# A change to a kernel

A Trainium2 kernel in raw Bass. Each change is traced through the code before it is run; then its result is given, and at the end why.

## The inputs

From the reference program:

~~~python
kernel_name = 'mk_macaron_d1_jaxref_r8_fa618f'
_drawn_inputs = setup_inputs
def setup_inputs(seed: int=0):
    np.random.seed(seed)
    _w = jnp.asarray
    def _L0_attn_setup():
        import jax, jax.numpy as jnp
        import numpy as np
        EMBED_DIM = 128
        NUM_HEADS = 16
        HEAD_DIM = EMBED_DIM // NUM_HEADS
        KERNEL_SIZE = 64
        B, L = (2, 256)
        key = jax.random.key(seed)
        ks = jax.random.split(key, 6)
        x = jax.random.normal(ks[0], (B, L, EMBED_DIM), dtype=jnp.float32)
        qkv_w = jax.random.normal(ks[1], (EMBED_DIM, 3 * EMBED_DIM), dtype=jnp.float32) / np.sqrt(EMBED_DIM)
        qkv_b = jnp.zeros((3 * EMBED_DIM,), dtype=jnp.float32)
        out_w = jax.random.normal(ks[2], (EMBED_DIM, EMBED_DIM), dtype=jnp.float32) / np.sqrt(EMBED_DIM)
        out_b = jnp.zeros((EMBED_DIM,), dtype=jnp.float32)
        proj = jax.random.normal(ks[3], (NUM_HEADS, HEAD_DIM, KERNEL_SIZE), dtype=jnp.float32) / np.sqrt(HEAD_DIM)
        return {'x': x, 'qkv_w': qkv_w, 'qkv_b': qkv_b, 'out_w': out_w, 'out_b': out_b, 'proj': proj}
    _L0_attn_in = _L0_attn_setup()
    def _L0_ffn_setup():
        import jax, jax.numpy as jnp
        import numpy as np
        B, S, D, F, E = (8, 128, 128, 512, 8)
        EPS = 1e-05
        key = jax.random.key(seed)
        ks = jax.random.split(key, 4)
        s = 0.02
        return {'input_features': jax.random.normal(ks[0], (B, S, D), jnp.float32), 'centroids': jax.random.normal(ks[1], (E, D), jnp.float32) * 0.1, 'ln_g': jnp.ones((E, D), jnp.float32), 'ln_b': jnp.zeros((E, D), jnp.float32), 'w1': jax.random.normal(ks[2], (E, D, F), jnp.float32) * s, 'b1': jnp.zeros((E, F), jnp.float32), 'w2': jax.random.normal(ks[3], (E, F, D), jnp.float32) * s, 'b2': jnp.zeros((E, D), jnp.float32)}
    _L0_ffn_in = _L0_ffn_setup()
    _d = {'L0_attn_x': _L0_attn_in['x'], 'L0_attn_qkv_w': _L0_attn_in['qkv_w'], 'L0_attn_qkv_b': _L0_attn_in['qkv_b'], 'L0_attn_out_w': _L0_attn_in['out_w'], 'L0_attn_out_b': _L0_attn_in['out_b'], 'L0_attn_proj': _L0_attn_in['proj'], 'L0_ffn_centroids': _L0_ffn_in['centroids'], 'L0_ffn_ln_g': _L0_ffn_in['ln_g'], 'L0_ffn_ln_b': _L0_ffn_in['ln_b'], 'L0_ffn_w1': _L0_ffn_in['w1'], 'L0_ffn_b1': _L0_ffn_in['b1'], 'L0_ffn_w2': _L0_ffn_in['w2'], 'L0_ffn_b2': _L0_ffn_in['b2']}
    _x0 = _d['L0_attn_x']
    _d['L0_attn_x'] = jax.random.normal(jax.random.fold_in(jax.random.key(seed), 1), (2, 1024, 128), dtype=_x0.dtype)
    del _x0
    return _d
def setup_inputs(seed=0):
    import zlib
    import numpy as np
    out = dict(_drawn_inputs(seed))
    spreads = {'L0_attn_qkv_b': (0.0, 0.1),
     'L0_attn_out_b': (0.0, 0.1),
     'L0_ffn_ln_g': (1.0, 0.6),
     'L0_ffn_ln_b': (0.0, 2.0),
     'L0_ffn_b1': (0.0, 0.558),
     'L0_ffn_b2': (0.0, 0.1)}
    factors = {}
    for name, (base, spread) in spreads.items():
        noise = np.random.default_rng([zlib.crc32(name.encode()), seed]).standard_normal(out[name].shape)
        drawn = base * np.exp(spread * noise) if base else spread * noise
        out[name] = jnp.asarray(drawn.astype(out[name].dtype))
    for name, factor in factors.items():
        out[name] = (out[name] * factor).astype(out[name].dtype)
    return out
~~~

## The kernel

This version passes the check below. Parts that the changes do not touch are left out, as marked.

~~~python
from contextlib import ExitStack
import concourse.bass as bass
from concourse import mybir
# ... lines 4 to 9 stand in the diff
LN_EPS = 1e-5
DEN_EPS = 1e-6
class FfnSignals:
    def __init__(self, sem, n):
        self.stats1 = sem(f"stats1_{n}")
        self.aggr1 = sem(f"aggr1_{n}")
# ... lines 16 to 26 stand in the diff
        self.gate = sem(f"gate_{n}")
        self.route = sem(f"route_{n}")
# ... lines 29 to 38 stand in the diff
        self.relu_act = sem(f"relu_act_{n}")
        self.relu_dve = sem(f"relu_dve_{n}")
        self.down = sem(f"down_{n}")
        self.rows_out = sem(f"rows_out_{n}")
        self.mixed = sem(f"mixed_{n}")
# ... lines 44 to 49 stand in the diff
    E, _, F = w1.shape
# ... lines 51 to 71 stand in the diff
            return ctx.enter_context(nc.sbuf_tensor(name, shape, dt))
        def sem(name):
            return ctx.enter_context(nc.semaphore(name))
        psum = ctx.enter_context(nc.psum_tensor("psum", [P, 8, 512], F32))
        ident = sb("ident", [P, P])
# ... lines 77 to 88 stand in the diff
        qkv_sb = sb("qkv_sb", [P, 3 * D])
        v_bias = sb("v_bias", [P, D])
        outw_sb = sb("outw_sb", [P, D])
        out_bias = sb("out_bias", [P, D])
        proj_sb = sb("proj_sb", [P, M])
        proj_wide = sb("proj_wide", [P, H, M])
        w_turned = sb("w_turned", [P, 2, P])
        w_feat = sb("w_feat", [P, 2, H * M])
        b_feat = sb("b_feat", [P, PAIRS, 2])
        x = sb("x", [P, NT + NB, D])
        f = sb("f", [P, NT, D])
        xn = sb("xn", [P, NT, D])
# ... lines 101 to 111 stand in the diff
        alpha = sb("alpha", [P, NT])
        is_best = sb("is_best", [P, NT, E])
        ranked = sb("ranked", [P, NT, E])
        best_rank = sb("best_rank", [P, NT])
        onehot = sb("onehot", [P, E, NT])
        n_e = sb("n_e", [P, E])
        over = sb("over", [P, E, NT])
# ... lines 119 to 124 left out
        offset = sb("offset", [P, E, NT])
        rank_at = sb("rank_at", [P, E, NT])
# ... lines 127 to 132 stand in the diff
        owner = sb("owner", [P, NS + 1], I32)
        rows_in = sb("rows_in", [P, 4, D])
        rec = sb("rec", [P, 4, REC])
        lnT = sb("lnT", [P, 2, P])
        hid = sb("hid", [P, 2, FC, P])
        rows_out = sb("rows_out", [P, 4, D])
        xa = sb("xa", [P, NB, D])
        xaT = sb("xaT", [P, NB, P])
        qT = sb("qT", [P, PAIRS, NB * P])
        kT = sb("kT", [P, PAIRS, NB * P])
        f_turned = qT[:, :, :].rearrange("p r t -> p (r t)")[:, 0:NT * P].rearrange("p (t q) -> p t q", q=P)
        v_raw = sb("v_raw", [P, NB, D])
        v_pair = sb("v_pair", [P, GROUPS, NB, PAIRS, 32])
# ... lines 146 to 151 stand in the diff
        heads_out = sb("heads_out", [P, PAIRS, 2, HD])
        heads_T = sb("heads_T", [P, P])
        proj_out = sb("proj_out", [P, D])
        stateT = sb("stateT", [P, 2, P])
        state = sb("state", [P, PAIRS, 32])
        x_loaded = [sem(f"x_loaded{q}") for q in range(NT // NB)]
# ... lines 158 to 165 stand in the diff
        cols_ready = sem("cols_ready")
        records_ready = sem("records_ready")
        wide_ready = sem("wide_ready")
        w_turned_psum = sem("w_turned_psum")
        w_turned_sb = sem("w_turned_sb")
# ... lines 171 to 177 stand in the diff
        wide_done = sem("wide_done")
# ... lines 179 to 198 left out
        def ring(o):
            return (1 + o) % 4
        def ring_value(i, o):
            return i * 4 + (12 + 16 * ((o + 1) // 4))
        def early(i, o, n):
            return isinstance(i, int) and i + o < n
        LOOP_FROM, LOOP_TO = 5, NS - 2
# ... lines 206 to 213 left out
        def _(sp):
            for q in range(NT // NB):
# ... lines 216 to 250 stand in the diff
                        sp.dma_start(out.rearrange("b (t p) d -> p (b t) d", p=P)[:, q * NB:(q + 1) * NB, :],
                                     x[:, q * NB:(q + 1) * NB, :]).then_inc(out_stored, 16)
# ... lines 253 to 259 stand in the diff
            nc.gpsimd.memset(eps_col[:, :], LN_EPS).then_inc(filled, 1)
            pool.wait_ge(filled, 6)
            nc.gpsimd.affine_select(out=ident[:, :], in_=ident[:, :], compare_op=ALU.not_equal, fill=1.0, base=0,
                                    pattern=[[-1, P]], channel_multiplier=1).then_inc(consts, 1)
            nc.gpsimd.affine_select(out=before[:, :], in_=before[:, :], compare_op=ALU.is_gt, fill=0.0, base=0,
                                    pattern=[[1, P]], channel_multiplier=-1).then_inc(consts, 1)
            nc.gpsimd.affine_select(out=causal[:, :], in_=causal[:, :], compare_op=ALU.is_ge, fill=0.0, base=0,
                                    pattern=[[1, P]], channel_multiplier=-1).then_inc(consts, 1)
            nc.gpsimd.iota(first_rank[:, :], pattern=[[-1, E]], base=E, channel_multiplier=0,
                           allow_small_or_imprecise_dtypes=True).then_inc(consts, 1)
            nc.gpsimd.iota(tile_edges[:, :], pattern=[[P, NT]], base=0, channel_multiplier=0,
# ... lines 271 to 279 stand in the diff
            nc.gpsimd.memset(v_pair[:, :, :, :, :], 0.0).then_inc(filled, 1)
# ... lines 281 to 287 left out
            nc.gpsimd.tensor_copy(records[:, :, B1:B1 + FC],
                                  cols[:, R_B1:R_B1 + E * FC].rearrange("p (e c) -> p e c", c=FC)
                                  ).then_inc(records_ready, 1)
# ... lines 291 to 294 left out
            for n in range(2):
                s = ffn[n]
                if n == 1:
                    with pool.Fori(0, B) as b:
                        for g in range(GROUPS):
# ... lines 300 to 302 left out
                            for k in range(NB):
                                nc.gpsimd.tensor_tensor(
                                    v_pair[:, g, k, :, 0:18].rearrange("p r (a d) -> p r a d", a=2)[:, :, :, 0:HD],
                                    src[:, k], bias, ALU.add).then_inc(v_ready, 1)
                                flat = v_head[:, g, k, :, :, :].rearrange("p r a w -> p r (a w)")
# ... lines 308 to 346 stand in the diff
                          ).then_inc(small_loaded, 16)
# ... lines 348 to 352 left out
            act.dma_start(records[:, :, W1:W1 + F], w1.rearrange("e d f -> d e f")).then_inc(experts_loaded, 16)
            act.dma_start(qkv_sb[:, :], qkv_w).then_inc(attn_loaded, 16)
            act.dma_start(proj_sb[:, :], proj.rearrange("h d m -> (h d) m")).then_inc(attn_loaded, 16)
            for c in range(FC):
                act.dma_start(records[:, :, W2 + c * D:W2 + (c + 1) * D],
                              w2[:, c * P:(c + 1) * P, :].rearrange("e p d -> p e d")).then_inc(experts_loaded, 16)
            act.dma_start(records[:, :, B2:B2 + D],
                          b2.rearrange("(o e) d -> o e d", o=1).broadcast_to([P, E, D])).then_inc(experts_loaded, 16)
            act.dma_start(v_bias[:, :], qkv_b.rearrange("(a d) -> a d", d=D)[2:3, :].broadcast_to([P, D])
                          ).then_inc(attn_loaded, 16)
            act.dma_start(outw_sb[:, :], out_w).then_inc(attn_loaded, 16)
            act.dma_start(out_bias[:, :], out_b.rearrange("(a d) -> a d", a=1).broadcast_to([P, D])
                          ).then_inc(attn_loaded, 16)
            def deviation(out_ap, var_ap, signal):
                nc.scalar.activation(out_ap, var_ap, ACT.Sqrt, bias=eps_col[:, 0:1]).then_inc(signal, 1)
            def blocks(q):
                return slice(q * NB, (q + 1) * NB)
# ... lines 370 to 395 stand in the diff
                    act.wait_ge(s.up, 2 * (i + o) + 1)
                    for c in range(FC // 2):
                        nc.scalar.activation(hid[:, par, c, :], psum[:, 4 + 2 * par, c * P:(c + 1) * P], ACT.Relu,
                                             bias=rec[:, ring(o), B1 + c:B1 + c + 1]).then_inc(s.relu_act, 1)
# ... lines 400 to 414 stand in the diff
                with act.Fori(LOOP_FROM, LOOP_TO - 3, 4) as i:
                    for o in range(4):
                        fetch(i, o + 2)
# ... lines 418 to 422 left out
                act.wait_ge(a_aggr, AGGR)
                deviation(dev[:, 0:NB], mv1[:, 1, 0:NB], a_dev)
                act.wait_ge(wide_done, 1)
                nc.scalar.activation(xaT[:, :, :], psum[:, 0, :], ACT.Copy).then_inc(wide_read, 1)
# ... lines 427 to 467 left out
        def _(pe):
# ... lines 469 to 473 left out
            for n in range(2):
                s = ffn[n]
                for q in range(NT // NB + 1):
                    if q < NT // NB:
                        pe.wait_ge(s.norm1, NB * (q + 1))
                        if q >= 2:
                            pe.wait_ge(s.f_turned_sb, q - 1)
                        for t in range(NB):
                            last = turn(q % 2, t * P, f[:, q * NB + t, :])
                        last.then_inc(s.f_turned, 1)
                    if q > 0:
# ... lines 485 to 487 left out
                        for t in range((q - 1) * NB, q * NB):
                            last = nc.tensor.matmul(psum[:, 2, t * E:(t + 1) * E], f_turned[:, t, :],
# ... lines 490 to 495 stand in the diff
                    last.then_inc(w_turned_psum, 1)
                    pe.wait_ge(w_turned_sb, 1)
                    pe.wait_ge(wide_ready, 1)
                    wide_flat = proj_wide[:, :, :].rearrange("p h m -> p (h m)")
                    for j in range(4):
                        nc.tensor.matmul(psum[:, 4 + j, :], w_turned[:, j // 2, :],
                                         wide_flat[:, (j % 2) * 512:(j % 2 + 1) * 512], start=True, stop=True
                                         ).then_inc(w_feat_psum, 1)
                    for r in range(PAIRS):
# ... lines 505 to 517 stand in the diff
                def up(i, o, par):
                    pe.wait_ge(s.inputs, i + (o + 1))
                    for c in range(FC):
                        last = nc.tensor.matmul(psum[:, 4 + 2 * par + c // 2, (c % 2) * P:(c % 2 + 1) * P],
                                                rec[:, ring(o), W1 + c * P:W1 + (c + 1) * P], lnT[:, par, :],
                                                start=True, stop=True)
                        if c % 2:
                            last.then_inc(s.up, 1)
                def down(i, o, par):
                    pe.wait_ge(s.relu_act, 2 * (i + o) + 2)
                    pe.wait_ge(s.relu_dve, 2 * (i + o) + 2)
                    for c in range(FC):
                        last = nc.tensor.matmul(psum[:, 2 + par, 0:D], hid[:, par, c, :],
                                                rec[:, ring(o), W2 + c * D:W2 + (c + 1) * D],
                                                start=(c == 0), stop=(c == FC - 1))
                    last.then_inc(s.down, 1)
                def tile_step(i, o):
                    up(i, o, (1 + o) % 2)
                    if not (isinstance(i, int) and i + o == NS - 1):
# ... lines 537 to 543 stand in the diff
                for o in range(-1, 4):
                    tile_step(1, o)
                with pe.Fori(LOOP_FROM, LOOP_TO - 3, 4) as i:
# ... lines 547 to 554 left out
                for t in range(NB):
                    last = turn(0, t * P, xa[:, t, :])
                last.then_inc(wide_done, 1)
                def values(b, g):
                    pe.wait_ge(wide_read, wide(b, g, 0))
                    for k in range(NB):
                        last = nc.tensor.matmul(psum[:, 1, k * P:(k + 1) * P], xaT[:, k, :], qkv_sb[:, 2 * D:3 * D],
# ... lines 562 to 570 left out
                def score(g, k, half):
                    at = slice(k * P, (k + 1) * P)
# ... lines 573 to 677 left out
        def _(dve):
            def norm_stats(tiles, source, stats_to, mv, stats_signal, aggr_signal, blocks_before):
                for k, t in enumerate(tiles):
                    nc.vector.bn_stats(stats_to[:, t, :], source(k)).then_inc(stats_signal, 1)
                q = slice(tiles[0], tiles[0] + NB)
                steps = blocks_before * AGGR
                dve.wait_ge(stats_signal, (blocks_before + 1) * NB)
                nc.vector.tensor_tensor(halves[:, 0, :], stats_to[:, q, 1], stats_to[:, q, 4], ALU.add
                                        ).then_inc(aggr_signal, 1)
                nc.vector.tensor_tensor(halves[:, 1, :], stats_to[:, q, 1], stats_to[:, q, 4], ALU.subtract
                                        ).then_inc(aggr_signal, 1)
                nc.vector.tensor_tensor(halves[:, 2, :], stats_to[:, q, 2], stats_to[:, q, 5], ALU.add
                                        ).then_inc(aggr_signal, 1)
                dve.wait_ge(aggr_signal, steps + 3)
                nc.vector.scalar_tensor_tensor(out=halves[:, 3, :], in0=halves[:, 1, :], scalar=0.25,
                                               in1=halves[:, 1, :], op0=ALU.mult, op1=ALU.mult
                                               ).then_inc(aggr_signal, 1)
                nc.vector.tensor_scalar(mv[:, 0, q], halves[:, 0, :], 0.5, None, ALU.mult).then_inc(aggr_signal, 1)
                dve.wait_ge(aggr_signal, steps + 5)
                nc.vector.scalar_tensor_tensor(out=mv[:, 1, q], in0=halves[:, 2, :], scalar=1.0 / D,
                                               in1=halves[:, 3, :], op0=ALU.mult, op1=ALU.add
                                               ).then_inc(aggr_signal, 1)
            def norm_apply(tiles, source, dest, mv, dev_, rstd_, dev_signal, rstd_signal, norm_signal, blocks_before):
                dve.wait_ge(dev_signal, blocks_before + 1)
                nc.vector.reciprocal(rstd_[:, tiles[0]:tiles[0] + NB], dev_[:, tiles[0]:tiles[0] + NB]
                                     ).then_inc(rstd_signal, 1)
                dve.wait_ge(rstd_signal, blocks_before + 1)
                for k, t in enumerate(tiles):
                    nc.vector.tensor_scalar(dest(k), source(k), mv[:, 0, t:t + 1], rstd_[:, t:t + 1],
                                            ALU.subtract, ALU.mult).then_inc(norm_signal, 1)
            for n in range(2):
# ... lines 709 to 748 stand in the diff
                link(nc.vector.tensor_tensor(ranked[:, :, :], is_best[:, :, :], over_first(first_rank[:, :], NT), ALU.mult))
# ... lines 750 to 759 stand in the diff
                tot3 = tot.rearrange("p (e t) -> p e t", t=NT)
                pre3 = psum[:, 3, 0:E * NT].rearrange("p (e t) -> p e t", t=NT)
                link(nc.vector.reduce_sum(n_e[:, :], tot3, AX_X))
                link(nc.vector.tensor_tensor(over[:, :, :], over_t(n_e[:, :], NT), over_first(tile_edges[:, :], E), ALU.is_gt))
# ... lines 764 to 767 left out
                link(nc.vector.tensor_tensor(start_e[:, :], tiles_upto[:, :], tiles_e[:, :], ALU.subtract))
                link(nc.vector.scalar_tensor_tensor(out=shift_e[:, :], in0=start_e[:, :], scalar=float(P),
                                                    in1=run_excl[:, :, 0], op0=ALU.mult, op1=ALU.subtract))
                link(nc.vector.tensor_tensor(offset[:, :, :], run_excl[:, :, :], over_t(shift_e[:, :], NT), ALU.add))
# ... lines 772 to 785 stand in the diff
                    dve.wait_ge(s.up, 2 * (i + o) + 2)
                    for c in range(FC // 2, FC):
                        nc.vector.tensor_scalar(hid[:, par, c, :], psum[:, 5 + 2 * par, (c - 2) * P:(c - 1) * P],
                                                rec[:, ring(o), B1 + c:B1 + c + 1], 0.0, ALU.add, ALU.max
                                                ).then_inc(s.relu_dve, 1)
                def result(i, o, par):
                    dve.wait_ge(s.down, i + (o + 1))
                    if not early(i, o, 4):
                        dve.wait_ge(s.rows_stored[ring(o)], ring_value(i, o - 4))
                    nc.vector.tensor_tensor(rows_out[:, ring(o), :], psum[:, 2 + par, 0:D],
                                            rec[:, ring(o), B2:B2 + D], ALU.add).then_inc(s.rows_out, 1)
# ... lines 797 to 808 left out
                for o in range(2):
                    tile_step(LOOP_TO, o)
# ... lines 811 to 817 stand in the diff
                    nc.vector.scalar_tensor_tensor(out=x[:, t, :], in0=mix[:, t, :], scalar=0.5,
                                                   in1=x[:, t, :], op0=ALU.mult, op1=ALU.add).then_inc(s.result, 1)
                if n == 1:
# ... lines 821 to 827 stand in the diff
                def mask(b, c, quad):
                    dve.wait_ge(scored, b * (4 * CHUNKS) + (4 * c + quad + 1))
                    nc.vector.tensor_tensor(scores[:, c % 2, quad, :, :],
                                            psum[:, 2 + quad, :].rearrange("p (r t) -> p r t", t=P),
                                            over_first(causal[:, :], NB), ALU.mult).then_inc(masked, 1)
                ctx4 = psum[:, 6, 0:2 * P].rearrange("p (r w) -> p r w", w=32)[:, :, 0:18].rearrange(
                    "p r (a w) -> p r a w", a=2)
                def divide(b, c):
                    dve.wait_ge(o_turned, b * CHUNKS + (c + 1))
                    nc.vector.tensor_scalar(den[:, :, :].unsqueeze(3), ctx4[:, :, :, HD:HD + 1], DEN_EPS, None,
                                            ALU.add).then_inc(den_ready, 1)
# ... lines 839 to 859 left out
                def add_out(b, c):
# ... lines 861 to 866 left out
                    at = bass.ds(b * CHUNKS + c, 1)
                    nc.vector.tensor_tensor(x[:, at, :], x[:, at, :], proj_out[:, :].unsqueeze(1), ALU.add
                                            ).then_inc(residual, 1)
                with dve.Fori(0, B) as b:
                    nc.vector.memset(state[:, :, :], 0.0).then_inc(state_ready, 1)
                    for g in range(GROUPS):
# ... lines 873 to 879 left out
                            mask(b, NB * g, quad)
# ... lines 881 to 891 stand in the diff
                                mask(b, c + 1, 1)
# ... lines 893 to 920 left out
~~~

## The check

Each version is built for the chip and then run in the instruction-level simulator with its race detector on. The run must end, and the outputs must be finite and agree with the reference within bounds. A version can fail by a data race, a semaphore race, a deadlock, NaN or inf, wrong values, a read of memory that it has not written, or a refusal by the build. The simulator fills memory that was never written with NaN and refuses most reads of bytes that still belong to an earlier tile.

## Change 1, to the kernel above

~~~diff
--- before.py
+++ after.py
@@ -4,6 +4,7 @@
 P = 128
 F32 = mybir.dt.float32
 I32 = mybir.dt.int32
+BF16 = mybir.dt.bfloat16
 ALU = mybir.AluOpType
 ACT = mybir.ActivationFunctionType
 AX_X = mybir.AxisListType.X
@@ -16,11 +17,11 @@
         self.dev1 = sem(f"dev1_{n}")
         self.rstd1 = sem(f"rstd1_{n}")
         self.norm1 = sem(f"norm1_{n}")
-        self.stats2 = sem(f"stats2_{n}")
-        self.aggr2 = sem(f"aggr2_{n}")
+        self.var2 = sem(f"var2_{n}")
         self.dev2 = sem(f"dev2_{n}")
         self.rstd2 = sem(f"rstd2_{n}")
         self.norm2 = sem(f"norm2_{n}")
+        self.xn_stored = sem(f"xn_stored_{n}")
         self.f_turned = sem(f"f_turned_{n}")
         self.f_turned_sb = sem(f"f_turned_sb_{n}")
         self.affinity = sem(f"affinity_{n}")
@@ -29,10 +30,11 @@
         self.onehot = sem(f"onehot_{n}")
         self.counts = sem(f"counts_{n}")
         self.table = sem(f"table_{n}")
-        self.positions = sem(f"positions_{n}")
-        self.scattered = sem(f"scattered_{n}")
+        self.place_hot = sem(f"place_hot_{n}")
+        self.inverse = sem(f"inverse_{n}")
+        self.sources = sem(f"sources_{n}")
+        self.targets = sem(f"targets_{n}")
         self.weights = sem(f"weights_{n}")
-        self.vectors = sem(f"vectors_{n}")
         self.rows_turned = sem(f"rows_turned_{n}")
         self.inputs = sem(f"inputs_{n}")
         self.up = sem(f"up_{n}")
@@ -44,6 +46,7 @@
         self.result = sem(f"result_{n}")
         self.rows_loaded = [sem(f"rows_loaded{r}_{n}") for r in range(4)]
         self.rows_stored = [sem(f"rows_stored{r}_{n}") for r in range(4)]
+        self.mix_loaded = [sem(f"mix_loaded{q}_{n}") for q in range(4)]
 def macaron_block(nc, x_in, qkv_w, qkv_b, out_w, out_b, proj, centroids, ln_g, ln_b, w1, b1, w2, b2, out):
     B, L, D = x_in.shape
     H, HD, M = proj.shape
@@ -51,21 +54,19 @@
     NT = B * L // P
     FC = F // P
     NS = (B * L + E * (P - 1)) // P
-    SPARE = 2
     NB = 4
     PAIRS = H // 2
     CHUNKS = L // P
     GROUPS = CHUNKS // NB
     assert D == P and F == 4 * P and H * HD == P and 2 * M == P and B * L % P == 0 and GROUPS == 2 and PAIRS == 8
     assert NS % 4 == 3
-    ZERO_DMAS = (NS + SPARE) // 5
-    assert ZERO_DMAS * 5 == NS + SPARE
+    assert NT // NB == 4
     AGGR = 6
     W1, W2, B2, B1, GG, BB = 0, F, F + FC * P, F + FC * P + D, F + FC * P + D + FC, F + FC * P + D + FC + 1
     REC = BB + 1
     R_B1, R_G, R_B, R_C, R_QB, NR = 0, E * FC, E * FC + E, E * FC + 2 * E, E * FC + 3 * E, E * FC + 3 * E + 2
-    sorted_in = nc.dram_tensor("sorted_in", [(NS + SPARE) * P, D], F32, kind="Internal").ap()
-    sorted_out = nc.dram_tensor("sorted_out", [NS * P, D], F32, kind="Internal").ap()
+    xn_rows = nc.dram_tensor("xn_rows", [NT * P, D], F32, kind="Internal").ap()
+    ffn_rows = nc.dram_tensor("ffn_rows", [(NT + NS) * P, D], F32, kind="Internal").ap()
     ctx = ExitStack()
     with ctx:
         def sb(name, shape, dt=F32):
@@ -77,12 +78,14 @@
         before = sb("before", [P, P])
         causal = sb("causal", [P, P])
         ones = sb("ones", [P, P])
-        zero_rows = sb("zero_rows", [P, 5 * D])
         head_block = sb("head_block", [P, H])
         first_rank = sb("first_rank", [P, E])
         tile_edges = sb("tile_edges", [P, NT])
         slots = sb("slots", [P, NS + 1])
         eps_col = sb("eps_col", [P, 1])
+        places = sb("places", [P, P])
+        partition = sb("partition", [P, 1])
+        spare_row = sb("spare_row", [P, NS + 1])
         rows = sb("rows", [NR, P])
         cols = sb("cols", [P, NR])
         records = sb("records", [P, E, REC])
@@ -101,11 +104,10 @@
         mix = xn
         stats = sb("stats", [P, NT, 6])
         mv1 = sb("mv1", [P, 2, NT])
-        mv2 = sb("mv2", [P, 2, NT])
         halves = sb("halves", [P, 4, NB])
         dev = sb("dev", [P, NT])
         rstd = sb("rstd", [P, NT])
-        stats_b = sb("stats_b", [P, NT, 6])
+        var_b = sb("var_b", [P, 2, NT])
         dev_b = sb("dev_b", [P, NT])
         rstd_b = sb("rstd_b", [P, NT])
         best = sb("best", [P, NT])
@@ -127,6 +129,14 @@
         chosen_at = sb("chosen_at", [P, E, NT])
         pos_f = sb("pos_f", [P, NT])
         pos = sb("pos", [P, NT], I32)
+        tile_place = sb("tile_place", [P, 2, NT], I32)
+        tile_place_f = sb("tile_place_f", [P, 2, NT])
+        token_f = sb("token_f", [P, NS + 1])
+        source = sb("source", [P, NS + 1], I32)
+        taken_row = sb("taken_row", [P, NS + 1])
+        empty_row = sb("empty_row", [P, NS + 1])
+        target_f = sb("target_f", [P, NS + 1])
+        target = sb("target", [P, NS + 1], I32)
         passed = sb("passed", [P, NS + 1, E])
         owner_f = sb("owner_f", [P, NS + 1])
         owner_at = sb("owner_at", [P, NS + 1])
@@ -146,6 +156,9 @@
         v_head = sb("v_head", [P, GROUPS, NB, PAIRS, 2, 32])
         k_rows = sb("k_rows", [P, PAIRS, P])
         scores = sb("scores", [P, 2, 4, NB, P])
+        hot = scores[:, :, :, :, :].rearrange("p a b c d -> p (a b c d)").bitcast(BF16)
+        place_hot = hot[:, 0:NT * P].rearrange("p (t k) -> p t k", k=P)
+        tile_hot = hot[:, NT * P:NT * (P + 3 * (NS + 1))].rearrange("p (t a s) -> p t a s", a=3, s=NS + 1)
         o_sb = sb("o_sb", [P, 2, P])
         den = sb("den", [P, PAIRS, 2])
         inv_den = sb("inv_den", [P, PAIRS, 2])
@@ -158,8 +171,6 @@
         small_loaded = sem("small_loaded")
         attn_loaded = sem("attn_loaded")
         experts_loaded = sem("experts_loaded")
-        zeros_ready = sem("zeros_ready")
-        zeroed = sem("zeroed")
         filled = sem("filled")
         consts = sem("consts")
         cols_psum = sem("cols_psum")
@@ -171,7 +182,6 @@
         w_feat_psum = sem("w_feat_psum")
         w_feat_sb = sem("w_feat_sb")
         b_feat_psum = sem("b_feat_psum")
-        gathered = [sem(f"gathered{t}") for t in range(NT)]
         out_stored = sem("out_stored")
         ffn = [FfnSignals(sem, n) for n in range(2)]
         a_stats, a_aggr, a_dev, a_rstd, a_norm = (sem(f"a_{s}") for s in ("stats", "aggr", "dev", "rstd", "norm"))
@@ -216,35 +226,18 @@
                 sp.dma_start(x[:, q * NB:(q + 1) * NB, :],
                              x_in.rearrange("b (t p) d -> p (b t) d", p=P)[:, q * NB:(q + 1) * NB, :]
                              ).then_inc(x_loaded[q], 16)
-            sp.wait_ge(zeros_ready, 1)
-            for q in range(ZERO_DMAS):
-                sp.dma_start(sorted_in.rearrange("(t p) d -> p t d", p=P)[:, 5 * q:5 * q + 5, :],
-                             zero_rows[:, :].rearrange("p (t d) -> p t d", d=D)).then_inc(zeroed, 16)
             for n in range(2):
                 s = ffn[n]
-                def load(i, o):
-                    if not early(i, o, 4):
-                        sp.wait_ge(s.rows_turned, i + (o - 3))
-                    sp.dma_start(rows_in[:, ring(o), :], sorted_in[bass.ds((i + o) * P, P), :]
-                                 ).then_inc(s.rows_loaded[ring(o)], 16)
-                def store(i, o):
-                    sp.wait_ge(s.rows_out, i + (o + 1))
-                    sp.dma_start(sorted_out[bass.ds((i + o) * P, P), :], rows_out[:, ring(o), :]
-                                 ).then_inc(s.rows_stored[ring(o)], 16)
-                sp.wait_ge(s.scattered, 16 * NT)
-                for o in range(-1, 3):
-                    load(1, o)
-                for o in range(-1, 4):
-                    load(1, o + 4)
-                    store(1, o)
-                with sp.Fori(LOOP_FROM, LOOP_TO - 3, 4) as i:
-                    for o in range(4):
-                        load(i, o + 4)
-                        store(i, o)
-                for o in range(2):
-                    store(LOOP_TO, o)
-                for o in (2, 3):
-                    sp.wait_ge(s.rows_loaded[ring(o)], ring_value(LOOP_TO, o))
+                for q in range(NT // NB):
+                    sp.wait_ge(s.norm2, NB * (q + 1))
+                    sp.dma_start(xn_rows.rearrange("(t p) d -> p t d", p=P)[:, q * NB:(q + 1) * NB, :],
+                                 xn[:, q * NB:(q + 1) * NB, :]).then_inc(s.xn_stored, 16)
+                for o in range(-2, 2):
+                    sp.wait_ge(s.rows_stored[ring(o)], ring_value(LOOP_TO, o))
+                for q in range(NT // NB):
+                    sp.dma_start(mix[:, q * NB:(q + 1) * NB, :],
+                                 ffn_rows.rearrange("(t p) d -> p t d", p=P)[:, q * NB:(q + 1) * NB, :]
+                                 ).then_inc(s.mix_loaded[q], 16)
                 if n == 1:
                     for q in range(NT // NB):
                         sp.wait_ge(s.result, NB * (q + 1))
@@ -253,7 +246,6 @@
                     sp.wait_ge(out_stored, 16 * (NT // NB))
         @block.gpsimd
         def _(pool):
-            nc.gpsimd.memset(zero_rows[:, :], 0.0).then_inc(zeros_ready, 1)
             fills = [(ident, 0.0), (before, 1.0), (causal, 1.0), (ones, 1.0), (head_block, 1.0)]
             for n, (t, value) in enumerate(fills):
                 nc.gpsimd.memset(t[:, :], value).then_inc(filled, 1)
@@ -271,9 +263,15 @@
                            allow_small_or_imprecise_dtypes=True).then_inc(consts, 1)
             nc.gpsimd.iota(slots[:, :], pattern=[[1, NS + 1]], base=0, channel_multiplier=0,
                            allow_small_or_imprecise_dtypes=True).then_inc(consts, 1)
+            nc.gpsimd.iota(places[:, :], pattern=[[1, P]], base=0, channel_multiplier=0,
+                           allow_small_or_imprecise_dtypes=True).then_inc(consts, 1)
+            nc.gpsimd.iota(partition[:, :], pattern=[[0, 1]], base=0, channel_multiplier=1,
+                           allow_small_or_imprecise_dtypes=True).then_inc(consts, 1)
+            nc.gpsimd.iota(spare_row[:, :], pattern=[[P, NS + 1]], base=NT * P, channel_multiplier=1,
+                           allow_small_or_imprecise_dtypes=True).then_inc(consts, 1)
             nc.gpsimd.affine_select(out=head_block[:, :], in_=head_block[:, :], compare_op=ALU.is_ge, fill=0.0,
                                     base=0, pattern=[[-HD, H]], channel_multiplier=1).then_inc(consts, 1)
-            pool.wait_ge(consts, 7)
+            pool.wait_ge(consts, 10)
             nc.gpsimd.affine_select(out=head_block[:, :], in_=head_block[:, :], compare_op=ALU.is_ge, fill=0.0,
                                     base=HD - 1, pattern=[[HD, H]], channel_multiplier=-1).then_inc(consts, 1)
             nc.gpsimd.memset(x[:, NT:NT + NB, :], 0.0).then_inc(filled, 1)
@@ -308,39 +306,25 @@
                                 for a in range(2):
                                     nc.gpsimd.tensor_tensor(flat[:, :, 41 * a:41 * a + HD], src[:, k, :, a, :],
                                                             bias[:, :, a, :], ALU.add).then_inc(v_ready, 1)
-                if n == 0:
-                    pool.wait_ge(zeroed, 16 * ZERO_DMAS)
-                pool.wait_ge(s.positions, 1)
-                pool.wait_ge(s.norm2, NT)
-                for t in range(NT):
-                    pool.indirect_dma_start(
-                        out=sorted_in[:, :], out_offset=bass.IndirectOffsetOnAxis(ap=pos[:, t:t + 1], axis=0),
-                        in_=xn[:, t, :], in_offset=None).then_inc(s.scattered, 16)
-                if n == 0:
-                    pool.wait_ge(experts_loaded, 16 * (2 + FC))
-                    pool.wait_ge(records_ready, 3)
-                pool.wait_ge(s.table, 1)
-                def fetch(i, o):
-                    at = pool.value_load(owner[0:1, bass.ds(i + o, 1)], min_val=0, max_val=(E - 1) * REC)
-                    if not early(i, o, 4):
-                        pool.wait_ge(s.rows_out, i + (o - 3))
-                    pool.wait_ge(s.weights, i + (o + 1))
-                    flat = records[:, :, :].rearrange("p e r -> p (e r)")[:, B2:]
-                    nc.gpsimd.tensor_copy(rec[:, ring(o), B2:REC], flat[:, bass.ds(at, REC - B2)]
-                                          ).then_inc(s.vectors, 1)
-                for o in range(-1, 4):
-                    fetch(1, o)
-                with pool.Fori(LOOP_FROM, LOOP_TO - 3, 4) as i:
-                    for o in range(4):
-                        fetch(i, o)
-                for o in range(2):
-                    fetch(LOOP_TO, o)
-                for o in range(-2, 2):
-                    pool.wait_ge(s.rows_stored[ring(o)], ring_value(LOOP_TO, o))
-                for t in range(NT):
-                    pool.indirect_dma_start(
-                        out=mix[:, t, :], out_offset=None, in_=sorted_out[:, :],
-                        in_offset=bass.IndirectOffsetOnAxis(ap=pos[:, t:t + 1], axis=0)).then_inc(gathered[t], 16)
+                pool.wait_ge(s.xn_stored, 16 * (NT // NB))
+                pool.wait_ge(s.sources, 1)
+                AHEAD = 3
+                for j in range(-AHEAD, NS):
+                    m = j + AHEAD
+                    if m < NS:
+                        if m >= 4:
+                            pool.wait_ge(s.rows_turned, m - 3)
+                        pool.indirect_dma_start(
+                            out=rows_in[:, m % 4, :], out_offset=None, in_=xn_rows[:, :],
+                            in_offset=bass.IndirectOffsetOnAxis(ap=source[:, m:m + 1], axis=0)
+                            ).then_inc(s.rows_loaded[m % 4], 16)
+                    if j == 0:
+                        pool.wait_ge(s.targets, 1)
+                    if j >= 0:
+                        pool.wait_ge(s.rows_out, j + 1)
+                        pool.indirect_dma_start(
+                            out=ffn_rows[:, :], out_offset=bass.IndirectOffsetOnAxis(ap=target[:, j:j + 1], axis=0),
+                            in_=rows_out[:, j % 4, :], in_offset=None).then_inc(s.rows_stored[j % 4], 16)
         @block.scalar
         def _(act):
             act.dma_start(rows[R_B1:R_B1 + E * FC, :], b1.rearrange("e (c p) -> (e c) p", p=P)
@@ -370,26 +354,21 @@
             act.wait_ge(filled, 6)
             for n in range(2):
                 s = ffn[n]
-                for step in range(NT // NB + 2):
+                for step in range(NT // NB + 1):
                     if step < NT // NB:
                         act.wait_ge(s.aggr1, AGGR * (step + 1))
                         deviation(dev[:, blocks(step)], mv1[:, 1, blocks(step)], s.dev1)
                     q = step - 1
-                    if 0 <= q < NT // NB:
+                    if q >= 0:
                         act.wait_ge(s.f_turned, q + 1)
                         nc.scalar.activation(f_turned[:, blocks(q), :], psum[:, q % 2, :], ACT.Copy
                                              ).then_inc(s.f_turned_sb, 1)
-                        act.wait_ge(s.aggr2, AGGR * (q + 1))
-                        deviation(dev_b[:, blocks(q)], mv2[:, 1, blocks(q)], s.dev2)
-                if n == 0:
-                    act.wait_ge(w_turned_psum, 1)
-                    nc.scalar.activation(w_turned[:, :, :], psum[:, 4, 0:2 * P], ACT.Copy).then_inc(w_turned_sb, 1)
-                    for j in range(4):
-                        act.wait_ge(w_feat_psum, j + 1)
-                        nc.scalar.activation(w_feat[:, j // 2, (j % 2) * 512:(j % 2 + 1) * 512],
-                                             psum[:, 4 + j, :], ACT.Copy).then_inc(w_feat_sb, 1)
-                    act.wait_ge(b_feat_psum, 1)
-                    nc.scalar.activation(b_feat[:, :, :], psum[:, 1, 0:2 * PAIRS], ACT.Copy).then_inc(w_feat_sb, 1)
+                act.wait_ge(s.var2, 2)
+                deviation(dev_b[:, :], var_b[:, 1, :], s.dev2)
+                act.wait_ge(s.rstd2, 1)
+                for t in range(NT):
+                    nc.scalar.activation(xn[:, t, :], f[:, t, :], ACT.Copy, scale=rstd_b[:, t:t + 1]
+                                         ).then_inc(s.norm2, 1)
                 act.wait_ge(s.route, 1)
                 nc.scalar.activation(alpha[:, :], best[:, :], ACT.Sigmoid).then_inc(s.gate, 1)
                 def relu(i, o, par):
@@ -400,15 +379,25 @@
                 def fetch(i, o):
                     at = act.value_load(owner[0:1, bass.ds(i + o, 1)], min_val=0, max_val=(E - 1) * REC)
                     if not early(i, o, 4):
-                        act.wait_ge(s.down, i + (o - 3))
+                        act.wait_ge(s.rows_out, i + (o - 3))
                     flat = records[:, :, :].rearrange("p e r -> p (e r)")
-                    nc.scalar.activation(rec[:, ring(o), W1:B2], flat[:, bass.ds(at, B2 - W1)], ACT.Copy
+                    nc.scalar.activation(rec[:, ring(o), :], flat[:, bass.ds(at, REC)], ACT.Copy
                                          ).then_inc(s.weights, 1)
                 if n == 0:
                     act.wait_ge(experts_loaded, 16 * (2 + FC))
+                    act.wait_ge(records_ready, 3)
                 act.wait_ge(s.table, 1)
                 for o in range(-1, 1):
                     fetch(1, o)
+                if n == 0:
+                    act.wait_ge(w_turned_psum, 1)
+                    nc.scalar.activation(w_turned[:, :, :], psum[:, 4, 0:2 * P], ACT.Copy).then_inc(w_turned_sb, 1)
+                    for j in range(4):
+                        act.wait_ge(w_feat_psum, j + 1)
+                        nc.scalar.activation(w_feat[:, j // 2, (j % 2) * 512:(j % 2 + 1) * 512],
+                                             psum[:, 4 + j, :], ACT.Copy).then_inc(w_feat_sb, 1)
+                    act.wait_ge(b_feat_psum, 1)
+                    nc.scalar.activation(b_feat[:, :, :], psum[:, 1, 0:2 * PAIRS], ACT.Copy).then_inc(w_feat_sb, 1)
                 for o in range(-1, 4):
                     fetch(1, o + 2)
                     relu(1, o, (1 + o) % 2)
@@ -490,6 +479,20 @@
                                                     cols[:, R_C:R_C + E], start=True, stop=True)
                 last.then_inc(s.affinity, 1)
                 if n == 0:
+                    pe.wait_ge(consts, 11)
+                pe.wait_ge(s.onehot, 1)
+                hot = onehot[:, :, :].rearrange("p e t -> p (e t)")
+                nc.tensor.matmul(psum[:, 3, 0:E * NT], before[:, :], hot, start=True, stop=True)
+                nc.tensor.matmul(psum[:, 3, E * NT:2 * E * NT], ones[:, :], hot, start=True, stop=True
+                                 ).then_inc(s.counts, 1)
+                for q in range(NT // NB):
+                    pe.wait_ge(s.place_hot, q + 1)
+                    for t in range(q * NB, (q + 1) * NB):
+                        last = nc.tensor.matmul(psum[:, 2, 0:3 * (NS + 1)], place_hot[:, t, :],
+                                                tile_hot[:, t, :, :].rearrange("p a s -> p (a s)"),
+                                                start=(t == 0), stop=(t == NT - 1))
+                last.then_inc(s.inverse, 1)
+                if n == 0:
                     pe.wait_ge(attn_loaded, 80)
                     for a in range(2):
                         last = turn(4, a * P, qkv_sb[:, a * D:(a + 1) * D])
@@ -505,13 +508,6 @@
                         last = nc.tensor.matmul(psum[:, 1, 2 * r:2 * r + 2], wide_flat[:, r * P:(r + 1) * P],
                                                 cols[:, R_QB:R_QB + 2], start=True, stop=True)
                     last.then_inc(b_feat_psum, 1)
-                if n == 0:
-                    pe.wait_ge(consts, 8)
-                pe.wait_ge(s.onehot, 1)
-                hot = onehot[:, :, :].rearrange("p e t -> p (e t)")
-                nc.tensor.matmul(psum[:, 3, 0:E * NT], before[:, :], hot, start=True, stop=True)
-                nc.tensor.matmul(psum[:, 3, E * NT:2 * E * NT], ones[:, :], hot, start=True, stop=True
-                                 ).then_inc(s.counts, 1)
                 def turn_rows(i, o, par):
                     pe.wait_ge(s.rows_loaded[ring(o)], ring_value(i, o))
                     turn(par, 0, rows_in[:, ring(o), :]).then_inc(s.rows_turned, 1)
@@ -537,7 +533,7 @@
                         turn_rows(i, o + 1, o % 2)
                     if not early(i, o, 1):
                         down(i, o - 1, o % 2)
-                pe.wait_ge(s.positions, 1)
+                pe.wait_ge(s.targets, 1)
                 if n == 0:
                     pe.wait_ge(w_feat_sb, 5)
                 turn_rows(1, -1, 0)
@@ -709,40 +705,38 @@
                 s = ffn[n]
                 if n == 1:
                     dve.wait_ge(residual, NT)
-                for step in range(NT // NB + 2):
+                for step in range(NT // NB + 1):
                     if step < NT // NB:
                         q = step
-                        ts_ = list(range(q * NB, (q + 1) * NB))
                         if n == 0:
                             dve.wait_ge(x_loaded[q], 16)
-                        norm_stats(ts_, lambda k: x[:, q * NB + k, :], stats, mv1, s.stats1, s.aggr1, q)
+                        norm_stats(list(range(q * NB, (q + 1) * NB)), lambda k: x[:, q * NB + k, :], stats, mv1,
+                                   s.stats1, s.aggr1, q)
                     if n == 0 and step == 0:
                         dve.wait_ge(cols_psum, 1)
                         nc.vector.tensor_copy(cols[:, :], psum[:, 3, 0:NR]).then_inc(cols_ready, 1)
                     q = step - 1
-                    if 0 <= q < NT // NB:
-                        ts_ = list(range(q * NB, (q + 1) * NB))
-                        norm_apply(ts_, lambda k: x[:, q * NB + k, :], lambda k: f[:, q * NB + k, :], mv1, dev, rstd,
-                                   s.dev1, s.rstd1, s.norm1, q)
-                        dve.wait_ge(s.norm1, NB * (q + 1))
-                        norm_stats(ts_, lambda k: f[:, q * NB + k, :], stats_b, mv2, s.stats2, s.aggr2, q)
-                    q = step - 2
-                    if 0 <= q < NT // NB:
-                        ts_ = list(range(q * NB, (q + 1) * NB))
-                        norm_apply(ts_, lambda k: f[:, q * NB + k, :], lambda k: xn[:, q * NB + k, :], mv2, dev_b,
-                                   rstd_b, s.dev2, s.rstd2, s.norm2, q)
+                    if q >= 0:
+                        norm_apply(list(range(q * NB, (q + 1) * NB)), lambda k: x[:, q * NB + k, :],
+                                   lambda k: f[:, q * NB + k, :], mv1, dev, rstd, s.dev1, s.rstd1, s.norm1, q)
+                dve.wait_ge(s.rstd1, NT // NB)
+                nc.vector.tensor_tensor(var_b[:, 0, :], mv1[:, 1, :], rstd[:, :], ALU.mult).then_inc(s.var2, 1)
+                dve.wait_ge(s.var2, 1)
+                nc.vector.tensor_tensor(var_b[:, 1, :], var_b[:, 0, :], rstd[:, :], ALU.mult).then_inc(s.var2, 1)
                 route = [0]
-                def link(ins):
-                    route[0] += 1
+                def link(ins, count=1):
+                    route[0] += count
                     ins.then_inc(s.route, 1)
                     dve.wait_ge(s.route, route[0])
                 def over_t(ap, width):
                     return ap.unsqueeze(2).broadcast_to([P, ap.shape[1], width])
                 def over_first(ap, count):
                     return ap.unsqueeze(1).broadcast_to([P, count, ap.shape[1]])
+                dve.wait_ge(s.dev2, 1)
+                nc.vector.reciprocal(rstd_b[:, :], dev_b[:, :]).then_inc(s.rstd2, 1)
                 dve.wait_ge(s.affinity, 1)
                 if n == 0:
-                    dve.wait_ge(consts, 8)
+                    dve.wait_ge(consts, 11)
                 aff = psum[:, 2, 0:NT * E].rearrange("p (t e) -> p t e", e=E)
                 link(nc.vector.reduce_max(best[:, :], aff, AX_X))
                 link(nc.vector.tensor_tensor(is_best[:, :, :], aff, over_t(best[:, :], E), ALU.is_ge))
@@ -750,10 +744,6 @@
                 link(nc.vector.reduce_max(best_rank[:, :], ranked[:, :, :], AX_X))
                 nc.vector.tensor_tensor(onehot[:, :, :].rearrange("p e t -> p t e"), ranked[:, :, :],
                                         over_t(best_rank[:, :], E), ALU.is_equal).then_inc(s.onehot, 1)
-                if n == 0:
-                    dve.wait_ge(attn_loaded, 80)
-                    nc.vector.tensor_tensor(proj_wide[:, :, :], over_first(proj_sb[:, :], H),
-                                            over_t(head_block[:, :], M), ALU.mult).then_inc(wide_ready, 1)
                 dve.wait_ge(s.counts, 1)
                 dve.wait_ge(s.onehot, 1)
                 tot = psum[:, 3, E * NT:2 * E * NT]
@@ -772,14 +762,41 @@
                 link(nc.vector.tensor_tensor(rank_at[:, :, :], pre3, offset[:, :, :], ALU.add))
                 link(nc.vector.tensor_tensor(chosen_at[:, :, :], rank_at[:, :, :], onehot[:, :, :], ALU.mult))
                 link(nc.vector.reduce_sum(pos_f[:, :], chosen_at[:, :, :].rearrange("p e t -> p t e"), AX_X))
-                nc.vector.tensor_copy(pos[:, :], pos_f[:, :]).then_inc(s.positions, 1)
+                link(nc.vector.tensor_copy(pos[:, :], pos_f[:, :]))
+                nc.vector.tensor_scalar(tile_place[:, 0, :], pos[:, :], P.bit_length() - 1, None,
+                                        ALU.logical_shift_right).then_inc(s.route, 1)
+                link(nc.vector.tensor_scalar(tile_place[:, 1, :], pos[:, :], P - 1, None, ALU.bitwise_and), 2)
+                link(nc.vector.tensor_copy(tile_place_f[:, :, :], tile_place[:, :, :]))
+                link(nc.vector.tensor_tensor(tile_hot[:, :, 0, :], over_t(tile_place_f[:, 0, :], NS + 1),
+                                             over_first(slots[:, :], NT), ALU.is_equal))
+                nc.vector.tensor_scalar(tile_hot[:, :, 1, :], tile_hot[:, :, 0, :], partition[:, 0:1], None,
+                                        ALU.mult)
+                nc.vector.tensor_tensor(tile_hot[:, :, 2, :], tile_hot[:, :, 0, :],
+                                        over_t(places[:, 0:NT], NS + 1), ALU.mult)
+                for q in range(NT // NB):
+                    nc.vector.tensor_tensor(place_hot[:, q * NB:(q + 1) * NB, :], over_first(places[:, :], NB),
+                                            over_t(tile_place_f[:, 1, q * NB:(q + 1) * NB], P), ALU.is_equal
+                                            ).then_inc(s.place_hot, 1)
                 link(nc.vector.tensor_tensor(passed[:, :, :], over_t(slots[:, :], E), over_first(tiles_upto[:, :], NS + 1), ALU.is_ge))
                 link(nc.vector.reduce_sum(owner_f[:, :], passed[:, :, :], AX_X))
                 link(nc.vector.tensor_scalar(owner_at[:, :], owner_f[:, :], float(E - 1), float(REC), ALU.min, ALU.mult))
                 nc.vector.tensor_copy(owner[:, :], owner_at[:, :]).then_inc(s.table, 1)
+                if n == 0:
+                    dve.wait_ge(attn_loaded, 80)
+                    nc.vector.tensor_tensor(proj_wide[:, :, :], over_first(proj_sb[:, :], H),
+                                            over_t(head_block[:, :], M), ALU.mult).then_inc(wide_ready, 1)
+                dve.wait_ge(s.inverse, 1)
+                inv = psum[:, 2, 0:3 * (NS + 1)].rearrange("p (a s) -> p a s", a=3)
+                link(nc.vector.tensor_tensor(taken_row[:, :], inv[:, 0, :], spare_row[:, :], ALU.mult))
+                link(nc.vector.tensor_tensor(empty_row[:, :], spare_row[:, :], taken_row[:, :], ALU.subtract))
+                link(nc.vector.tensor_scalar(token_f[:, :], inv[:, 2, :], float(P), None, ALU.mult))
+                link(nc.vector.tensor_tensor(token_f[:, :], inv[:, 1, :], token_f[:, :], ALU.add))
+                nc.vector.tensor_copy(source[:, :], token_f[:, :]).then_inc(s.sources, 1)
+                link(nc.vector.tensor_tensor(target_f[:, :], token_f[:, :], empty_row[:, :], ALU.add))
+                nc.vector.tensor_copy(target[:, :], target_f[:, :]).then_inc(s.targets, 1)
                 def scaled(i, o, par):
                     dve.wait_ge(s.rows_turned, i + (o + 1))
-                    dve.wait_ge(s.vectors, i + (o + 1))
+                    dve.wait_ge(s.weights, i + (o + 1))
                     nc.vector.tensor_scalar(lnT[:, par, :], psum[:, par, 0:P], rec[:, ring(o), GG:GG + 1],
                                             rec[:, ring(o), BB:BB + 1], ALU.mult, ALU.add).then_inc(s.inputs, 1)
                 def relu(i, o, par):
@@ -811,7 +828,8 @@
                 result(LOOP_TO, 1, 0)
                 dve.wait_ge(s.gate, 1)
                 for t in range(NT):
-                    dve.wait_ge(gathered[t], 16 * (n + 1))
+                    if t % NB == 0:
+                        dve.wait_ge(s.mix_loaded[t // NB], 16)
                     nc.vector.scalar_tensor_tensor(out=mix[:, t, :], in0=mix[:, t, :], scalar=alpha[:, t:t + 1],
                                                    in1=f[:, t, :], op0=ALU.mult, op1=ALU.add).then_inc(s.mixed, 1)
                     dve.wait_ge(s.mixed, t + 1)
@@ -821,7 +839,7 @@
                     continue
                 dve.wait_ge(s.result, NT)
                 dve.wait_ge(filled, 9)
-                dve.wait_ge(consts, 8)
+                dve.wait_ge(consts, 11)
                 norm_stats(list(range(NB)), lambda k: x[:, k, :], stats, mv1, a_stats, a_aggr, 0)
                 norm_apply(list(range(NB)), lambda k: x[:, k, :], lambda k: xa[:, k, :], mv1, dev, rstd,
                            a_dev, a_rstd, a_norm, 0)
@@ -881,11 +899,11 @@
                         blocks = b * GROUPS + (g + 1)
                         for k in range(NB):
                             c = NB * g + k
-                            source = lambda j: x[:, bass.ds(blocks * NB + j, 1), :].squeeze(1)
+                            next_x = lambda j: x[:, bass.ds(blocks * NB + j, 1), :].squeeze(1)
                             if k == 0:
-                                norm_stats(list(range(NB)), source, stats, mv1, a_stats, a_aggr, blocks)
+                                norm_stats(list(range(NB)), next_x, stats, mv1, a_stats, a_aggr, blocks)
                             if k == 1:
-                                norm_apply(list(range(NB)), source, lambda j: xa[:, j, :], mv1, dev, rstd,
+                                norm_apply(list(range(NB)), next_x, lambda j: xa[:, j, :], mv1, dev, rstd,
                                            a_dev, a_rstd, a_norm, blocks)
                             if k < NB - 1:
                                 mask(b, c + 1, 0)
~~~

### Trace

1. Inventory, in diff order.
- Dtype and signals: BF16. `stats2`, `aggr2`, `positions`, `scattered`, `vectors` go; `var2`, `xn_stored`, `place_hot`, `inverse`, `sources`, `targets`, `mix_loaded[4]` come.
- Constants and DRAM: `SPARE` and the zero DMAs go; `xn_rows` has 2048 rows, `ffn_rows` (16+23)*128.
- SBUF: `zero_rows`, `mv2`, `stats_b` go; `places`, `partition`, `spare_row`, `var_b`, index tables come; `place_hot` and `tile_hot` alias `scores` as bf16.
- SP: stores `xn`, waits for all result stores, loads `mix`.
- Pool: three more iotas, `consts` 8 to 11, row gathers and scatters; its `fetch` goes.
- ACT: one `dev2`, sixteen scaled copies to `xn`, full-record `fetch`, w_feat block moved down.
- PE: counts moved earlier, inverse matmul in bank 2, wait on `targets`.
- DVE: analytic second variance, one-hots, inverse decoding, `weights` and `mix_loaded` waits, a lambda renamed.

2. Sizes. NT=16, NS=(2048+1016)//128=23, which keeps `NS % 4 == 3`. `scores` holds 4096 fp32 = 8192 bf16 per partition. `place_hot` takes 2048 and `tile_hot` 16*72=1152, ending at 3200. Semaphores: +5 in each of two sets, minus `zeros_ready`, `zeroed` and 16 `gathered`: net -8. SBUF loses 2560 B of `zero_rows` plus two smaller tables, against small additions.

3. Constants. The `consts` order is three selects, first_rank, tile_edges, slots (6), places, partition, spare_row (9), head_block (10), second head_block (11). `pool.wait_ge(consts, 10)` guards the second select; PE and DVE wait for 11.

4. Second norm. `f=(x-mean)*rstd` has mean about zero and variance `var*rstd^2`. The two `var_b` products compute that, with `dve.wait_ge(s.var2, 1)` between them. Does `rstd` exist for every block? `dve.wait_ge(s.rstd1, 4)` says so. ACT waits `var2` 2, raises `dev2`; DVE waits for it, then `reciprocal` raises `rstd2`, which ACT awaits. Could ACT read `f` early? It has already passed `f_turned` 4, and PE raised that after `norm1` 16. The circular-wait question also closes: in the printed lines of its loop PE needs only `norm1` and `f_turned_sb`, both produced before this exchange. `activation(..., Copy, scale=[P,1])` uses the per-partition scale pointer that the Trainium skill's page "ScalarE: Activation LUTs" describes.

5. Inverse table. `pos` is at most 2943; shift 7 and mask 127 give tile and place. Both writes raise `route`, and `link(..., 2)` waits for both before the float copy. Equality with `slots` gives plane 0; link waits; plane 1 multiplies by partition (0..127), plane 2 by tile (0..15). Those integers are exact in bf16. Out[k,s] sums at most one token over the 128 rows and 16 matmuls, fp32 into PSUM: exact.

6. Planes 1 and 2 carry no `then_inc`. Can PE read them early? PE first waits `place_hot` 1, raised by a later DVE instruction. The PSUM page calls the VectorE queue strict FIFO and says engine-attached updates fire on completion. Issue order alone would not give completion. The checked kernel has SP wait `result` at 4(q+1) out of 16 increments, a prefix count that already needs VectorE instructions to finish in order. The same property covers these two writes, so this rests on FIFO completion and not on a counted increment.

7. Bank 2. `aff` reads finish through `link` waits before any `place_hot`. The t=0 matmul has `start=True`, the next fifteen accumulate, and no other matmul is issued to the bank between them. DVE waits `inverse`, reads planes 0, 2, 1, then raises `sources` and `targets`. The first `down` into bank 2 comes after `pe.wait_ge(s.targets, 1)`. Bank 3's `pre3` read also precedes `targets`. For n=0, `b_feat` in bank 1 is read before `w_feat_sb` 5, which PE awaits before turning rows.

8. Alias lifetime. At n=0 DVE passes `inverse` before any `mask` writes `scores`. At n=1 `residual` NT follows the last chunk's output, so PE's reads of scores are over.

9. Rows. token = partition + 128*tile. A taken place has target = token; an empty one gets 2048+128s+p, unique and below 4992 for s≤22. Column 23 is computed but never used by the loops. Empty places gather row 0: written and finite. All 2048 real rows of `ffn_rows` are written once.

10. Gather ring. j=-3..0 issues m=0..3; m=4 (j=1) waits `rows_turned` 1, freeing slot 0. Middle: m=12 waits 9, so tile 8 is turned. Last: m=22 waits 19. Slot m%4 equals `ring(o)`. Tile 0 expects 16, tile 4 expects 32. Each slot has one load in flight.

11. Could Pool stall PE? `rows_out` for tile j needs PE to turn j+2 before `down(j)`. Gather j+2 was issued at iteration j-1, before the wait on `rows_out` j+1. That closes. DVE's result for j waits on store j-4, already issued. SP's last waits are 80 (tile 19) and 96 for tiles 20, 21, 22: the counts for slots 3, 0, 1, 2.

12. `fetch` writes the whole record. Slot reuse waits `rows_out` i+o-3, when DVE has used B2 and PE and both relus are finished. Circular? Fetch of tile T+2 needs result T-2, which needs `down(T-2)` in PE step T-1, and tile T's weights were fetched two steps earlier. No cycle. ACT reading its own B1 bias: `s.up` follows `inputs`, and `scaled` waits `weights`. `ds(at, REC)` with at ≤7*REC stays inside. Removed Pool waits reappear as `act.wait_ge(records_ready, 3)`.

13. ACT's moved block: it needs `w_turned_psum`, which PE issues after `inverse` and `attn_loaded` 80. `wide_ready` is raised by DVE before it waits for `inverse`. `table` precedes both. No cycle.

14. DRAM. Pool waits `xn_stored` 64, the full sum of four DMAs. SP overwrites `xn` through `mix` after `rows_stored`, whose issue followed that wait. DVE waits each `mix_loaded[q]` 16. At n=1 rewriting `xn_rows`, `source`, `target`, `rows_out` is reached only through DVE's passage of n=0's `mix_loaded`. The scatters of one pass write disjoint rows.

15. Names: `source` is now an SBUF table, and the later lambda in the same function became `next_x`, so no local shadowing breaks `source[:, :]`. The omitted lines are not judged.

16. Weighing: no certain fault. The riskiest new access is PE's read of the unsignalled planes, closed by `pe.wait_ge(s.place_hot, q + 1)` over FIFO completion. Acceptance of the integer immediates and the bitcast view by the builder is the remaining doubt. The forecast is a pass.

Verdict before the run: it passes the check (chance of passing: 84 in 100).

### Result

The version passed the check.

## Why change 1 passed

A near version failed with a data race:

~~~text
RaceCondition: Single-core race (core 0)
WRITE(ffn_rows) without proper synchronization with prior op WRITE(ffn_rows) that updates rows_stored2_0 to 80, but this WRITE only waited on rows_stored2_0 >= 64. Both are SDMA packets (numbered per (queue, engine) ring, over the whole run, in the order their producers registered them): prior is packet #40 on SWDGE queue 0 (qPoolDynamic) engine 8; current is packet #42 on SWDGE queue 0 (qPoolDynamic) engine 8: same ring (engine 8), but no packet from #40 up to (not including) #42 carries DMB or WB, and a bit on the later packet itself orders nothing before it. Remedy: DMB or WB on the earlier [cut]
[cut]
~~~

From that version to this one (the hunks that bear on the fault; 3 others are left out):

~~~diff
--- before.py
+++ after.py
@@ -67,5 +67,5 @@
     R_B1, R_G, R_B, R_C, R_QB, NR = 0, E * FC, E * FC + E, E * FC + 2 * E, E * FC + 3 * E, E * FC + 3 * E + 2
     xn_rows = nc.dram_tensor("xn_rows", [NT * P, D], F32, kind="Internal").ap()
-    ffn_rows = nc.dram_tensor("ffn_rows", [(NT + 1) * P, D], F32, kind="Internal").ap()
+    ffn_rows = nc.dram_tensor("ffn_rows", [(NT + NS) * P, D], F32, kind="Internal").ap()
     ctx = ExitStack()
     with ctx:
@@ -86,5 +86,5 @@
         places = sb("places", [P, P])
         partition = sb("partition", [P, 1])
-        spare_row = sb("spare_row", [P, 2])
+        spare_row = sb("spare_row", [P, NS + 1])
         rows = sb("rows", [NR, P])
         cols = sb("cols", [P, NR])
@@ -134,4 +134,5 @@
         token_f = sb("token_f", [P, NS + 1])
         source = sb("source", [P, NS + 1], I32)
+        taken_row = sb("taken_row", [P, NS + 1])
         empty_row = sb("empty_row", [P, NS + 1])
         target_f = sb("target_f", [P, NS + 1])
@@ -267,11 +268,9 @@
             nc.gpsimd.iota(partition[:, :], pattern=[[0, 1]], base=0, channel_multiplier=1,
                            allow_small_or_imprecise_dtypes=True).then_inc(consts, 1)
-            nc.gpsimd.iota(spare_row[:, 0:1], pattern=[[0, 1]], base=NT * P, channel_multiplier=1,
-                           allow_small_or_imprecise_dtypes=True).then_inc(consts, 1)
-            nc.gpsimd.iota(spare_row[:, 1:2], pattern=[[0, 1]], base=-NT * P, channel_multiplier=-1,
+            nc.gpsimd.iota(spare_row[:, :], pattern=[[P, NS + 1]], base=NT * P, channel_multiplier=1,
                            allow_small_or_imprecise_dtypes=True).then_inc(consts, 1)
             nc.gpsimd.affine_select(out=head_block[:, :], in_=head_block[:, :], compare_op=ALU.is_ge, fill=0.0,
                                     base=0, pattern=[[-HD, H]], channel_multiplier=1).then_inc(consts, 1)
-            pool.wait_ge(consts, 11)
+            pool.wait_ge(consts, 10)
             nc.gpsimd.affine_select(out=head_block[:, :], in_=head_block[:, :], compare_op=ALU.is_ge, fill=0.0,
                                     base=HD - 1, pattern=[[HD, H]], channel_multiplier=-1).then_inc(consts, 1)
@@ -789,6 +788,6 @@
                 dve.wait_ge(s.inverse, 1)
                 inv = psum[:, 2, 0:3 * (NS + 1)].rearrange("p (a s) -> p a s", a=3)
-                link(nc.vector.tensor_scalar(empty_row[:, :], inv[:, 0, :], spare_row[:, 1:2], spare_row[:, 0:1],
-                                             ALU.mult, ALU.add))
+                link(nc.vector.tensor_tensor(taken_row[:, :], inv[:, 0, :], spare_row[:, :], ALU.mult))
+                link(nc.vector.tensor_tensor(empty_row[:, :], spare_row[:, :], taken_row[:, :], ALU.subtract))
                 link(nc.vector.tensor_scalar(token_f[:, :], inv[:, 2, :], float(P), None, ALU.mult))
                 link(nc.vector.tensor_tensor(token_f[:, :], inv[:, 1, :], token_f[:, :], ALU.add))
~~~

The riskiest place is the run of scatters into `ffn_rows`. Pool issues scatter j after `pool.wait_ge(s.rows_out, j + 1)` and does not wait for the scatter just before it to land (of the stores, DVE's result for tile j waits only for store j-4), so scatters that close together need disjoint rows.

The near version had one spare block: `ffn_rows` had (16+1)*128 rows, and `spare_row[:, 0:1]` gave 2048+p. Place p, if empty in two tiles, sent both scatters to the same row. The message fits: `rows_stored2_0` reaches 80 at tile 18 (2, 6, 10, 14, 18, five times 16), and a later write, likely tile 19, 20 or 21, was ordered only up to 64, which is tile 14. Both packets sit on engine 8's ring. The Trainium skill's page "DMA: Bandwidth & Descriptors" says that two DMAs through one engine are not ordered and that the completion semaphore is what orders them.

Here `pattern=[[P, NS + 1]], base=NT * P, channel_multiplier=1` gives 2048+128s+p. `empty_row`, which is `spare_row` minus `taken_row`, keeps that value only where the place is empty. Every empty place then has its own row, at most 4991 of 4992, and each taken place writes its token's own row. The deciding rule comes from the message and that page; the uniqueness comes from the code. `mix` loads only the first 2048 rows, so the near version's clash fell on rows that are never read.

The trace in hindsight. The forecast was right. Step 9 decided it ("unique and below 4992"), with step 14 adding that scatters of one pass "write disjoint rows". Step 16 nevertheless named the unsignalled planes as riskiest; the scatter targets were where the near version failed.

The counts in steps 2, 5, 10 and 11 recompute, including 80, 96, 96, 96 for slots 3, 0, 1, 2.

The pass settles the builder's acceptance of the bf16 view and integer immediates, and shows the checker accepts step 6's unsignalled planes. On a chip, step 6 still infers completion order from a FIFO queue. Step 8 and the claim in step 4 that PE needs "only" two signals lean on left-out lines.

To carry over. When a kernel issues indirect scatters without waiting for earlier ones to land, compute the target of its padding entries too: the rows they write must be distinct across all scatters in flight, even if those rows are never read.
